# A change to a kernel

A Trainium2 kernel in raw Bass. Each change is traced through the code before it is run; then its result is given, and at the end why.

## The inputs

The reference program's inputs, by name, type and shape:

~~~text
x: float32 [32, 32, 512]
ctx_1024: float32 [32, 257, 512]
mask_1x1xSxS2_ik0: int32 [1, 1, 32, 257]
L0_xattn_Wq: float32 [512, 512]
L0_xattn_bq: float32 [512]
L0_xattn_Wk: float32 [512, 512]
L0_xattn_bk: float32 [512]
L0_xattn_Wv: float32 [512, 512]
L0_xattn_bv: float32 [512]
L0_xattn_Wo: float32 [512, 512]
L0_xattn_bo: float32 [512]
L0_attn_Wq: float32 [512, 512]
L0_attn_bq: float32 [512]
L0_attn_Wk: float32 [512, 512]
L0_attn_bk: float32 [512]
L0_attn_Wv: float32 [512, 512]
L0_attn_bv: float32 [512]
L0_ffn_W1: float32 [8, 512, 2048]
L0_ffn_W2: float32 [8, 2048, 512]
L0_ffn_Wg: float32 [512, 8]
L0_ffn_bg: float32 [8]
~~~

## The kernel

This version passes the check below. Parts that the changes do not touch are left out, as marked.

~~~python
from contextlib import ExitStack
from itertools import count
import concourse.bass as bass
from concourse import mybir
F32 = mybir.dt.float32
F16 = mybir.dt.float16
I32 = mybir.dt.int32
U32 = mybir.dt.uint32
ALU = mybir.AluOpType
ACT = mybir.ActivationFunctionType
AX_X = mybir.AxisListType.X
P = 128
B, S, D = 32, 32, 512
L = 257
H = 16
DK = D // H
KC = D // P
HC = P // DK
T = B * S
NT = T // P
PB = 2
STEPS = B // PB
# ... lines 23 to 28 stand in the diff
CB = CAP - P
ROUNDS = -(-T // CAP)
PIECES = 8
NF = D // 2
HT = NT // 2
EPS = 1e-5
SX = 2.0 ** 8
SW = 2.0 ** 12
# ... lines 37 to 44 left out
def perceiver_block(nc, i, out):
    ctx = ExitStack()
    with ctx:
        def sem(name):
            return ctx.enter_context(nc.semaphore(name))
        KB = 1024
# ... lines 51 to 57 stand in the diff
            n = 2 if dt == F16 else 4
            for x in shape:
                n *= x
            return n
        def view(off, shape, dt, parts=P):
# ... lines 63 to 75 left out
            def take(self, shape, dt, parts=P):
                v = view(self.at, shape, dt, parts)
                self.at += -(-size(shape, dt) // 32) * 32
                assert self.at <= self.end, (self.at, self.end)
                return v
# ... lines 81 to 83 left out
        ident16 = keep.take([P], F16)
# ... lines 85 to 95 left out
        recip = keep.take([PAIRS], F32)
# ... lines 97 to 122 left out
        ab = [keep.take([2, 2, 4], F16) for _ in range(2)]
        xa = Region(28 * KB, 204 * KB)
        q_off = xa.at
        qT = [xa.take([KC, T], F16) for _ in range(2)]
        wk_off = xa.at
        wk = [xa.take([KC, D], F16) for _ in range(2)]
        wv = [xa.take([KC, D], F16) for _ in range(2)]
        wo_off = xa.at
        wo = [xa.take([KC, D], F16) for _ in range(2)]
        attT = [xa.take([KC, T], F16) for _ in range(2)]
        lnT = attT
        stage_off = xa.at
        ctx_stage = [xa.take([KC, PB * LM], F32) for _ in range(2)]
        ctx_hl = [[xa.take([KC, PB * LM], F16) for _ in range(2)] for _ in range(2)]
        wq = ctx_hl[1]
        kT_off = xa.at
        kT = [xa.take([KC, PB, L + 1], F16) for _ in range(2)]
        v_hl = [xa.take([PB * 2, D], F16) for _ in range(2)]
        q_bd = [xa.take([KC, PB, P], F16) for _ in range(2)]
# ... lines 142 to 153 stand in the diff
        klast = [xa.take([KC, B], F16) for _ in range(2)]
        ctxl_stage = xa.take([KC, B], F32)
        ctxl = [xa.take([KC, B], F16) for _ in range(2)]
        bk_col = xa.take([KC], F32)
        bv_col = xa.take([KC], F32)
        mask_int = view(sm_off, [L], I32)
# ... lines 160 to 166 left out
        assert wt_off >= xa.at
# ... lines 168 to 182 left out
        dft = [fa.take([2, 2, NF], F16) for _ in range(2)]
        idft = fa.take([KC, NF], F32)
# ... lines 185 to 188 left out
        spec = [[fa.take([KC, D], F32) for _ in range(2)] for _ in range(3)]
# ... lines 190 to 204 left out
        hid_hl = [ea.take([FC, CAP], F16) for _ in range(2)]
        hid_f = [ea.take([2, CAP], F32) for _ in range(4)]
        xs = ea.take([KC, 2, CAP], F16)
        yT = ea.take([KC, CAP], F32)
        y_rows = [ea.take([D], F32), ea.take([D], F32, parts=CB)]
# ... lines 210 to 219 stand in the diff
        e_landed0 e_landed1 e_landed2 e_landed3 e_hi e_lo perm_done xs_ps xs_done h_ps gelu_done h_hi h_lo
        y_ps y_done yt_ps y_out ids_done rows_landed scattered shifted ranks_moved""".split()
        s = {n: sem(n) for n in names}
        def from_zero(count):
            return max(count, 0) if isinstance(count, int) else count
# ... lines 225 to 232 left out
        def _(sp):
# ... lines 234 to 238 left out
            for src, dst in ((i["ident16"], ident16), (i["bq"], bq_col), (i["bk"], bk_col),
# ... lines 240 to 251 left out
            sp.dma_start(ctx_stage[0], i["ctx_t"][0]).then_inc(s["ctx_landed0"], 16)
            sp.wait_ge(s["w_lo"], 2)
            sp.dma_start(ctx_stage[1], i["ctx_t"][1]).then_inc(s["ctx_landed1"], 16)
# ... lines 255 to 262 left out
            sp.wait_ge(s["last_lo"], 2)
            for n in range(2):
                sp.dma_start(i["vlast_dram"][n], vlast[n]).then_inc(s["vlast_stored"], 16)
            sp.wait_ge(s["vlast_stored"], 32)
            for rows, n in ((0, 0), (PAIRS, 0), (2 * PAIRS, 1), (3 * PAIRS, 1)):
# ... lines 268 to 283 stand in the diff
                sp.dma_start(e_stage[n % 4], src[bass.ds(e * 4 + n % 4, 1)].rearrange("a p x -> p (a x)")
                             ).then_inc(s[f"e_landed{n % 4}"], 16)
            sp.wait_ge(s["fold_ps"], 3 * KC)
            sp.wait_ge(s["pv_free"], STEPS * PB)
            for n in range(PIECES):
                load_piece(0, n, from_zero(n - 3))
            sp.wait_ge(s["x2_done"], NT)
            sp.dma_start(i["x2_dram"].rearrange("(t p) d -> p t d", p=P), x_tok).then_inc(s["x2_stored"], 16)
            def rest_of_round(r):
                with sp.Fori(1, E) as e:
# ... lines 294 to 297 left out
            with sp.If(sp.value_load(more_rounds[0:1, 0:1], min_val=0, max_val=1) > 0):
                with sp.Fori(1, ROUNDS) as r:
# ... lines 300 to 303 left out
        def _(pool):
            g = nc.gpsimd
            def power(n):
                ts = slice(LN_GROUPS[n][0], LN_GROUPS[n][-1] + 1)
# ... lines 308 to 313 left out
            g.memset(vl_cur, 0.0).then_inc(s["last_zero"], 1)
            for n in range(KC * 2):
                pool.wait_ge(s["q_f32"], n + 1)
                half, c = divmod(n, KC)
                g.tensor_copy(qT[0][:, c, half * D:(half + 1) * D], q_f[n % 2]).then_inc(s["q_hi"], 1)
# ... lines 319 to 332 stand in the diff
                    pool.wait_ge(s["pv_ps"], from_zero(st * 2 - 2))
                    pool.sem_inc(s["pool_waits"], 1)
                    g.tensor_tensor(vl_cur[0:LAST_ROWS],
# ... lines 336 to 347 stand in the diff
                    for n in range(2):
                        for b in range(PB):
                            g.tensor_tensor(q_bd[n][:, :, b, :].rearrange("p c (r q) -> p c r q", r=HC),
                                            qT[n][:, :, bass.ds(st * (PB * S) + b * S, S)].unsqueeze(2)
                                            .broadcast_to((P, KC, HC, S)),
                                            own_head.unsqueeze(1).unsqueeze(3).broadcast_to((P, KC, HC, S)), ALU.mult)
                        last = g.tensor_copy(kT[n][:, :, :, LM], klast[n][:, :, bass.ds(st * PB, PB)])
                    last.then_inc(s["q_ready"], 1)
                if prev:
                    pool.wait_ge(s["pv_free"], st * 2)
                    pool.sem_inc(s["pool_waits"], 1)
                    for n in range(2):
# ... lines 360 to 370 stand in the diff
            with pool.Fori(1, STEPS // 2 - 1) as k:
                for par in range(2):
                    step(k * 2 + par)
            step(STEPS - 2)
            weight_sums(2)
            step(STEPS - 1)
            step(STEPS, cur=False)
            def l2_lo(t):
                pool.wait_ge(s["l2_hi"], t + 1)
                g.tensor_tensor(l2_tile(1, t), l2_f[:, t, :], l2_tile(0, t), ALU.subtract).then_inc(s["l2_lo"], 1)
# ... lines 381 to 390 left out
            def scatter(n):
                pool.wait_ge(s["y_out"], n + 1)
                pool.sem_inc(s["pool_waits"], 1)
# ... lines 394 to 398 left out
            def expert(n, prev=True):
                for k in range(FC // 2):
                    pool.wait_ge(s["gelu_done"], n * 8 + k + 1)
                    pool.sem_inc(s["pool_waits"], 1)
# ... lines 403 to 407 left out
                pool.sem_inc(s["pool_waits"], 1)
# ... lines 409 to 412 left out
            def round_(r):
# ... lines 414 to 418 left out
                pool.sem_inc(s["pool_waits"], 1)
# ... lines 420 to 425 left out
        def _(act):
            a = nc.scalar
            def hi(dst, src, scale):
                return a.activation(dst, src, ACT.Copy, scale=scale)
            def weight_hi(dst, src, landed):
                act.wait_ge(s[landed], 16)
                hi(dst[0], src, SW).then_inc(s["w_hi"], 1)
# ... lines 433 to 440 left out
            for n in range(KC * 2):
# ... lines 442 to 446 left out
                act.wait_ge(s["q_lo"], from_zero(n - 1))
                c = n % KC
                a.activation(q_f[n % 2], (BC, BD)[n % 2][:], ACT.Identity, bias=bq_scaled[:, c:c + 1],
                             scale=1.0 / SW).then_inc(s["q_f32"], 1)
                if n == 4:
                    act.wait_ge(s["ctxl_landed"], 16)
                    hi(ctxl[0], ctxl_stage, SX).then_inc(s["ctxl_split"], 1)
                    act.wait_ge(s["ab_split"], 1)
                    hi(ab[0], ab_sd, SW).then_inc(s["ab_split"], 1)
                    weight_hi(wv, wv_stage, "wv_landed")
                if n == 5:
                    weight_hi(wo, wo_stage, "wo_landed")
                if n == 6:
                    act.wait_ge(s["ctx_landed0"], 16)
                    hi(ctx_hl[0][0], ctx_stage[0], SX).then_inc(s["split_hi"], 1)
            act.wait_ge(s["last_ps"], 1)
            hi(klast[0], BE[:, 0:KC * B].rearrange("p (c b) -> p c b", c=KC), SK / (SX * SW)).then_inc(s["last_hi"], 1)
            act.wait_ge(s["last_ps"], 2)
            hi(vlast[0], BF[0:B, :], 1.0 / SW).then_inc(s["last_hi"], 1)
            def mixing_weights_hi(k, n):
# ... lines 467 to 469 left out
                hi(wt[k][n][0], (wt_sum[k], wt_b[k])[n], SW).then_inc(s["wt_hi"], 1)
            def fold_hi(n):
                act.wait_ge(s["fold_ps"], n + 1)
                hi(wf[n // KC][0][:, n % KC, :], FOLD_BANKS[n % 4][:], SF / (SW * SW)).then_inc(s["fold_hi"], 1)
            def step(st, par, landed, cur=True, prev=True, nxt=True, mixing=None):
                n0 = st * 8
# ... lines 476 to 482 stand in the diff
                        fold_hi(2 * c + 1)
# ... lines 484 to 490 stand in the diff
                    act.wait_ge(s["s_neg"], m * 2 + 1 + b)
                    for j in range(b * KC, b * KC + KC):
                        a.activation(sm[:, j, :], sm[:, j, :], ACT.Exp, bias=neg_max[:, j:j + 1],
                                     scale=ISD / (SX * SK), accum_out=score_sums[:, j:j + 1]
                                     ).then_inc(s["exp_done"], 1)
# ... lines 496 to 520 stand in the diff
                if prev:
                    act.wait_ge(s["att_copied"], from_zero(st - 1))
                    for b in range(PB):
                        act.wait_ge(s["pv_ps"], st * 2 - 1 + b)
                        for r in range(HC):
                            rows = slice(r * DK, (r + 1) * DK)
                            last = hi(att_st[0][rows, :, b, :],
                                      (BG, BH)[b][rows, :].rearrange("p (c x) -> p c x", c=KC)[:, :, r * S:(r + 1) * S],
                                      1.0 / SP_)
                        last.then_inc(s["pv_hi"], 1)
# ... lines 531 to 534 left out
                if cur:
                    exp(st, 0)
                v_hi(2)
                if cur:
                    p_hi(st, 0)
                v_hi(3)
            step(0, 0, 16, prev=False)
# ... lines 542 to 549 left out
            hi(dft_bias, BG[:, 0:KC * 4].rearrange("p (c m) -> p c m", c=KC), 1.0 / (SW * SW)).then_inc(s["abias_done"], 1)
            def piece_hi(n, k):
                act.wait_ge(s[f"e_landed{k % 4}"], n * 32 + (16 * (k // 4) + 16))
                hi(w_hl[k][0], e_stage[k % 4], SG if k < 4 else S2).then_inc(s["e_hi"], 1)
            tokens_hi(ln1T_tile, NT, 0)
            act.wait_ge(s["abias_done"], 1)
            def l2_split(t):
# ... lines 557 to 560 left out
                hi(l2_tile(0, t), l2_f[:, t, :], 1.0).then_inc(s["l2_hi"], 1)
# ... lines 562 to 565 left out
            for n, (m, c, half) in enumerate(SPEC_ORDER):
# ... lines 567 to 573 left out
                if n == 18:
                    act.wait_ge(s["gate_landed"], 16 * 8)
                    hi(wg_hl[0], wg_stage, SG).then_inc(s["wg_split"], 1)
# ... lines 577 to 596 left out
            def expert(n, nxt=True):
                for k in range(FC // 2):
                    act.wait_ge(s["h_ps"], n * 8 + k + 1)
                    act.wait_ge(s["h_lo"], from_zero(n * 8 + k - 3))
# ... lines 601 to 608 left out
                for c in range(KC):
                    act.wait_ge(s["y_ps"], n * 4 + c + 1)
                    hi(yT[:, c, :], (BC, BD)[c % 2][:, 0:CAP], 1.0 / (S2 * SH)).then_inc(s["y_done"], 1)
# ... lines 612 to 626 left out
        def _(dve):
            v = nc.vector
            chain = count(1)
            def lo(dst, src, scale, h):
                return v.scalar_tensor_tensor(dst, src, scale, h, ALU.mult, ALU.subtract)
            def variances(ts, scale=1.0):
# ... lines 633 to 636 left out
                v.tensor_scalar(var_eps[:, ts[0]:ts[-1] + 1], mean_var[:, ts[0]:ts[-1] + 1, 1], EPS, scale, ALU.add,
                                ALU.mult).then_inc(s["ln_var"], 1)
            def normalise(n, dst):
                dve.wait_ge(s["ln_rstd"], n + 1)
                for t in LN_GROUPS[n]:
                    v.tensor_scalar(dst[:, t, :], x_tok[:, t, :], mean_var[:, t, 0:1], rstd[:, t:t + 1],
                                    ALU.subtract, ALU.mult).then_inc(s["ln_out"], 1)
# ... lines 644 to 648 left out
            def weight_lo(n, w, src):
                dve.wait_ge(s["w_hi"], n + 1)
                lo(w[1], src, SW, w[0]).then_inc(s["w_lo"], 1)
# ... lines 652 to 662 left out
            v.tensor_scalar(bq_scaled, bq_col, SX, None, ALU.mult).then_inc(s["bq_done"], 1)
# ... lines 664 to 668 left out
            v.tensor_scalar(k_bias[0], bk_all, SK, None, ALU.mult).then_inc(s["chain_dve"], 1)
# ... lines 670 to 672 left out
            def query_lo(n):
                half, c = divmod(n, KC)
                cols = slice(half * D, (half + 1) * D)
                dve.wait_ge(s["q_hi"], n + 1)
                v.tensor_tensor(qT[1][:, c, cols], q_f[n % 2], qT[0][:, c, cols], ALU.subtract).then_inc(s["q_lo"], 1)
# ... lines 678 to 683 left out
            v.tensor_scalar(bv_bc[0], bv_all, SW, None, ALU.mult).then_inc(s["chain_dve"], 1)
# ... lines 685 to 688 left out
            v.tensor_tensor(ab_sd[:, 1], ab_stage[:, 0], ab_stage[:, 1], ALU.subtract).then_inc(s["ab_split"], 1)
# ... lines 690 to 692 left out
            lo(ctxl[1], ctxl_stage, SX, ctxl[0]).then_inc(s["ctxl_split"], 1)
            dve.wait_ge(s["ab_split"], 2)
            lo(ab[1], ab_sd, SW, ab[0]).then_inc(s["ab_split"], 1)
# ... lines 696 to 700 left out
            lo(ctx_hl[0][1], ctx_stage[0], SX, ctx_hl[0][0]).then_inc(s["split_lo"], 1)
            query_lo(7)
            dve.wait_ge(s["last_hi"], 1)
            lo(klast[1], BE[:, 0:KC * B].rearrange("p (c b) -> p c b", c=KC), SK / (SX * SW), klast[0]
               ).then_inc(s["last_lo"], 1)
            dve.wait_ge(s["last_hi"], 2)
            lo(vlast[1], BF[0:B, :], 1.0 / SW, vlast[0]).then_inc(s["last_lo"], 1)
            dve.wait_ge(s["bias_landed"], 16)
            dve.wait_ge(s["bias_ps"], 1)
            v.scalar_tensor_tensor(bias_tile, BG[:], 1.0 / (SW * SW), bo_bc, ALU.mult, ALU.add
                                   ).then_inc(s["bias_done"], 1)
            def mixing_weights_lo(k, n):
                dve.wait_ge(s["wt_hi"], 2 * k + n + 1)
                lo(wt[k][n][1], (wt_sum[k], wt_b[k])[n], SW, wt[k][n][0]).then_inc(s["wt_lo"], 1)
            def fold_lo(n):
                dve.wait_ge(s["fold_hi"], n + 1)
                lo(wf[n // KC][1][:, n % KC, :], FOLD_BANKS[n % 4][:], SF / (SW * SW), wf[n // KC][0][:, n % KC, :]
                   ).then_inc(s["fold_free"], 1)
            def step(st, par, cur=True, prev=True, nxt=True, mixing=None):
                n0 = st * 8
# ... lines 721 to 727 stand in the diff
                        fold_lo(2 * c + 1)
# ... lines 729 to 735 stand in the diff
                def scores(j):
                    bank = (BC, BD)[j % 2]
                    dve.wait_ge(s["s_ps"], n0 + j + 1)
                    v.scalar_tensor_tensor(sm[:, j, :], bank[:, 0:L], bank[:, L:L + 1], mask_bias,
                                           ALU.add, ALU.add).then_inc(s["s_free"], 1)
                def maxima(b):
                    js = slice(b * KC, b * KC + KC)
                    dve.wait_ge(s["s_free"], n0 + 4 + 4 * b)
                    v.reduce_max(row_max[:, js], sm[:, js, :], AX_X).then_inc(s["s_max"], 1)
                    dve.wait_ge(s["s_max"], st * 2 + 1 + b)
                    v.tensor_scalar(neg_max[:, js], row_max[:, js], -ISD / (SX * SK), None, ALU.mult
                                    ).then_inc(s["s_neg"], 1)
                def reciprocals(m, b):
                    js = slice(b * KC, b * KC + KC)
                    dve.wait_ge(s["exp_done"], m * 8 + 4 + 4 * b)
                    v.tensor_scalar(sums_scaled[:, js], score_sums[:, js], 1.0 / SP_, None, ALU.mult
                                    ).then_inc(s["sums_sc"], 1)
                    dve.wait_ge(s["sums_sc"], m * 2 + 1 + b)
                    v.reciprocal(recip[:, js], sums_scaled[:, js]).then_inc(s["recip_done"], 1)
# ... lines 755 to 780 stand in the diff
                k_lo(3)
                if mixing is not None:
                    mixing_weights_lo(mixing, 0)
                if prev:
                    for b in range(PB):
                        dve.wait_ge(s["pv_hi"], st * 2 - 1 + b)
                        for r in range(HC):
                            rows = slice(r * DK, (r + 1) * DK)
                            last = lo(att_st[1][rows, :, b, :],
                                      (BG, BH)[b][rows, :].rearrange("p (c x) -> p c x", c=KC)[:, :, r * S:(r + 1) * S],
                                      1.0 / SP_, att_st[0][rows, :, b, :])
                        last.then_inc(s["pv_free"], 1)
                v_lo(0)
# ... lines 794 to 800 stand in the diff
                    scores(1)
                v_lo(1)
                if cur:
                    scores(2)
# ... lines 805 to 810 left out
                if cur:
# ... lines 812 to 815 left out
                if cur:
                    p_lo(st, 0)
            step(0, 0, prev=False)
            step(1, 1, mixing=0)
            with dve.Fori(1, STEPS // 2 - 1) as k:
# ... lines 821 to 825 left out
            def x1(t):
                dve.wait_ge(s["wo_ps"], t + 1)
                v.scalar_tensor_tensor(x_tok[:, t, :], (BE, BF, BA, BB)[t % 4][:], 1.0 / (SX * SW), x_tok[:, t, :],
                                       ALU.mult, ALU.add).then_inc(s["x1_done"], 1)
# ... lines 830 to 846 left out
            def piece_lo(n, k):
                dve.wait_ge(s["e_hi"], n * 8 + k + 1)
                lo(w_hl[k][1], e_stage[k % 4], SG if k < 4 else S2, w_hl[k][0]).then_inc(s["e_lo"], 1)
            rr, ii, ri, ir = (bind_sums[:, n] for n in range(4))
            a1, a2, b2 = (lhs_bind[:, n] for n in range(3))
            def bind(half, parity):
# ... lines 853 to 857 left out
                v.tensor_tensor(prod, k_, v_, ALU.mult).then_inc(s["products"], 1)
# ... lines 859 to 862 left out
                v.tensor_tensor(prod[:, 1], k_[:, 1], v_[:, 0], ALU.mult).then_inc(s["products"], 1)
# ... lines 864 to 896 left out
            def x2(t):
                bank = (BA, BB, BE, BF)[t % 4]
                even, odd = bank[:, 0:NF], bank[:, NF:D]
                both = x_tok[:, t, :].rearrange("p (h n) -> p h n", h=2)
# ... lines 901 to 905 left out
                v.tensor_tensor(both[:, 1], both[:, 1], odd, ALU.subtract).then_inc(s["x2_done"], 1)
                dve.wait_ge(s["x2_done"], t + 1)
                return v.bn_stats(stats[:, t, :], x_tok[:, t, :])
            def l2_lo(t):
                dve.wait_ge(s["l2_hi"], t + 1)
                v.tensor_tensor(l2_tile(1, t), l2_f[:, t, :], l2_tile(0, t), ALU.subtract).then_inc(s["l2_lo"], 1)
# ... lines 912 to 927 left out
            lo(wg_hl[1], wg_stage, SG, wg_hl[0]).then_inc(s["wg_split"], 1)
# ... lines 929 to 931 left out
            for n, (t, u) in ((5, LN_GROUPS[5]), (6, LN_GROUPS[6])):
# ... lines 933 to 936 left out
                if n == 5:
                    dve.wait_ge(s["ln_rstd"], n + 1)
                    v.scalar_tensor_tensor(shift[:, t:u + 1], mean_var[:, t:u + 1, 0], -1.0, rstd[:, t:u + 1],
                                           ALU.mult, ALU.mult).then_inc(s["l2_shift"], 1)
# ... lines 941 to 950 left out
            v.scalar_tensor_tensor(
                logits, BC[:, 0:NT * E].rearrange("p (t e) -> p t e", e=E), 1.0 / (SX * SG), by_tile(bg_bc),
                ALU.mult, ALU.add).then_inc(s["chain_dve"], 1)
# ... lines 954 to 958 left out
            v.tensor_tensor(score, is_max, by_tile(rank_order), ALU.mult).then_inc(s["chain_dve"], 1)
# ... lines 960 to 964 left out
            v.scalar_tensor_tensor(slot_of, BD[:, 0:NT * E].rearrange("p (t e) -> p t e", e=E), 1.0, onehot16,
                                   ALU.add, ALU.mult).then_inc(s["chain_dve"], 1)
# ... lines 967 to 982 left out
            def rows_out(n):
# ... lines 984 to 986 left out
                v.tensor_tensor(y_rows[1], BF[0:CB, :], x2_rows[1], ALU.add).then_inc(s["y_out"], 1)
# ... lines 988 to 1017 left out
            def round_(r, first):
                slots(r * E, 0)
                if first:
                    dve.wait_ge(s["count_ps"], 1)
                    v.reduce_max(most, BE[:, 0:E], AX_X).then_inc(s["chain_dve"], 1)
# ... lines 1023 to 1052 left out
        def _(pe):
            m = nc.tensor
            def product(out_ap, pairs):
                pairs = list(pairs)
# ... lines 1057 to 1059 left out
            def split_product(out_ap, w, x, wi, xi):
                return product(out_ap, [(u[wi(c)], z[xi(c)]) for c in range(KC) for u, z in hl_passes(w, x)])
            def transpose_tokens(base, src, half):
                for t in range(half * HT, (half + 1) * HT):
                    pe.wait_ge(s["ln_out"], base + t + 1)
                    pe.wait_ge(s["tr_free"], from_zero(base + t - 3))
# ... lines 1066 to 1068 left out
            def queries(ns):
                for n in ns:
                    half, c = divmod(n, KC)
                    pe.wait_ge(s["q_f32"], from_zero(n - 1))
                    split_product((BC, BD)[n % 2][:], wq, lnT,
                                  lambda k: (slice(None), k, slice(c * P, (c + 1) * P)),
                                  lambda k: (slice(None), k, slice(half * D, (half + 1) * D))).then_inc(s["q_ps"], 1)
# ... lines 1076 to 1097 left out
            for c in range(KC):
                last = split_product(BE[:, c * B:(c + 1) * B], wk, ctxl,
                                     lambda k: (slice(None), k, slice(c * P, (c + 1) * P)),
                                     lambda k: (slice(None), k, slice(None)))
            last.then_inc(s["last_ps"], 1)
            split_product(BF[0:B, :], ctxl, wv, lambda k: (slice(None), k, slice(None)),
                          lambda k: (slice(None), k, slice(None))).then_inc(s["last_ps"], 1)
            pe.wait_ge(s["w_lo"], 4)
            split_product(BG[:], bv_bc, wo, lambda k: (slice(None), k, slice(None)),
                          lambda k: (slice(None), k, slice(None))).then_inc(s["bias_ps"], 1)
            def fold(n):
                mm, c = divmod(n, KC)
                if n in (0, 2):
                    pe.wait_ge(s["s_free"], STEPS * 8 - (n == 0))
                if n in (1, 3):
                    pe.wait_ge(s["proj_free"], STEPS * 8 - (n == 1))
                pe.wait_ge(s["fold_free"], from_zero(n - 3))
                for parity in range(2):
                    last = product(FOLD_BANKS[n % 4][:, parity * NF:(parity + 1) * NF],
                                   [(u[:, k, c * P:(c + 1) * P], z[:, parity, k, :]) for k in range(2)
                                    for u, z in hl_passes(wt[mm][parity], dft)])
                last.then_inc(s["fold_ps"], 1)
            def step(st, par, cur=True, prev=True):
# ... lines 1121 to 1128 stand in the diff
                        fold(2 * c)
# ... lines 1130 to 1157 stand in the diff
                    b, c = divmod(j, KC)
                    pe.wait_ge(s["s_free"], from_zero(n0 + j - 1))
                    product((BC, BD)[j % 2][:, 0:L + 1],
                            [(u[:, c, b, :], z[:, c, b, :]) for u, z in hl_passes(q_bd, kT)]
                            ).then_inc(s["s_ps"], 1)
                if cur:
# ... lines 1164 to 1186 stand in the diff
                    pe.wait_ge(s["q_ready"], st + 1)
                    pe.wait_ge(s["proj_free"], n0 + 4)
                    scores(0)
                    scores(1)
                v_proj(1)
                if cur:
# ... lines 1193 to 1195 left out
                if cur:
# ... lines 1197 to 1199 left out
                if cur:
                    scores(6)
                    scores(7)
            step(0, 0, prev=False)
            step(1, 1)
            with pe.Fori(1, STEPS // 2 - 1) as k:
# ... lines 1206 to 1210 left out
            pe.wait_ge(s["dft_landed"], 32)
            step(STEPS, 0, cur=False)
            pe.wait_ge(s["ab_split"], 3)
            pe.wait_ge(s["pv_free"], STEPS * PB - 1)
# ... lines 1215 to 1220 left out
            pe.wait_ge(s["att_copied"], STEPS)
            for t in range(NT):
                pe.wait_ge(s["x1_done"], from_zero(t - 3))
                if t == 2:
                    pe.wait_ge(s["fold_free"], 3 * KC)
                split_product((BE, BF, BA, BB)[t % 4][:], attT, wo,
                              lambda k: (slice(None), k, slice(t * P, (t + 1) * P)),
                              lambda k: (slice(None), k, slice(None))).then_inc(s["wo_ps"], 1)
# ... lines 1229 to 1234 left out
            def spectra(ns):
                for n in ns:
                    mm, c, half = SPEC_ORDER[n]
                    pe.wait_ge(s["spec_done"], from_zero(n - 1))
                    split_product((BC, BD)[n % 2][:], wf[mm], ln1T[half],
                                  lambda k: (slice(None), k, slice(c * P, (c + 1) * P)),
                                  lambda k: (slice(None), k, slice(None))).then_inc(s["spec_ps"], 1)
            def back(t, parity):
                pe.wait_ge(s["x2_done"], from_zero(t - 3))
# ... lines 1244 to 1247 left out
            def gate_transpose(t):
                pe.wait_ge(s["l2_lo"], t + 1)
                pe.wait_ge(s["lt_done"], from_zero(t - 1))
                bank = (BG, BH)[t % 2][:].bitcast(F16)
                for n in range(2):
                    for c in range(KC):
                        slot = n * KC + c
# ... lines 1255 to 1266 left out
            pe.wait_ge(s["idft_landed"], 16)
# ... lines 1268 to 1296 left out
            product(BE[:, 0:E], [(ones16, onehot16[:, k, :]) for k in range(NT)]).then_inc(s["count_ps"], 1)
            def gather(n, c):
                bank = (BG, BH)[c % 2]
                pe.wait_ge(s["perm_done"], 2 * n + 2)
                pe.wait_ge(s["xs_done"], from_zero(n * 4 + c - 1))
# ... lines 1302 to 1318 left out
            def expert(n, prev=True, nxt=True):
                pe.wait_ge(s["xs_done"], n * 4 + 4)
                for k in range(FC // 2):
                    pe.wait_ge(s["e_lo"], n * 8 + k // 2 + 1)
                    pe.wait_ge(s["gelu_done"], from_zero(n * 8 + k - 1))
# ... lines 1324 to 1335 left out
                for c in range(KC):
                    pe.wait_ge(s["e_lo"], n * 8 + 5 + c)
                    pe.wait_ge(s["y_done"], from_zero(n * 4 + c - 1))
# ... lines 1339 to 1361 left out
def host_constants():
# ... lines 1363 to 1373 left out
    hi = fs.astype(np.float16)
    dft16 = np.stack([hi, (fs - hi).astype(np.float16)])
# ... lines 1376 to 1402 left out
    last = c[:, LM].reshape(B, KC, P).transpose(2, 1, 0)
# ... lines 1404 to 1431 left out
~~~

## The check

Each version is built for the chip and then run in the instruction-level simulator with its race detector on. The run must end, and the outputs must be finite and agree with the reference within bounds. A version can fail by a data race, a semaphore race, a deadlock, NaN or inf, wrong values, a read of memory that it has not written, or a refusal by the build. The simulator fills memory that was never written with NaN and refuses most reads of bytes that still belong to an earlier tile.

## Change 1, to the kernel above

~~~diff
--- before.py
+++ after.py
@@ -23,6 +23,7 @@
 LAST_ROWS = 4 * PB * (D // P)
 LM = 256
 PAIRS = PB * KC
+P_BLOCKS = 2 * KC * LM // P + 1
 E, FF = 8, 2048
 FC = FF // P
 CAP = 160
@@ -51,7 +52,7 @@
         arena = ctx.enter_context(nc.sbuf_tensor("arena", [P, 204 * KB // 4], F32))
         banks = [ctx.enter_context(nc.psum_tensor(f"bank{n}", [P, 512], F32)) for n in range(8)]
         BA, BB, BC, BD, BE, BF, BG, BH = banks
-        proj_banks = (BA, BB)
+        proj_banks = (BA, BB, BE, BF)
         TR_BANKS = (BE, BF, BG, BH)
         FOLD_BANKS = (BC, BA, BD, BB)
         def size(shape, dt):
@@ -142,12 +143,12 @@
         sm_off = xa.at
         sm = xa.take([PAIRS, L], F32)
         p_off = xa.at
-        p_all = xa.take([2, PAIRS, L + 1], F16)
-        p_hl = [p_all[:, n] for n in range(2)]
+        p_rows = [xa.take([P_BLOCKS * P], F16) for _ in range(PB)]
+        p_hl = [[z[:, n * KC * LM:(n + 1) * KC * LM].rearrange("p (c x) -> p c x", c=KC) for z in p_rows] for n in range(2)]
+        p_last = [z[:, 2 * KC * LM:2 * KC * LM + LAST_ROWS].rearrange("p (r n j) -> p r n j", r=2, n=2) for z in p_rows]
         pt_off = xa.at
-        pT = xa.take([PB, 2, 2, KC, P], F16)
-        p_last = xa.take([P], F16)
-        pT_last = xa.take([P], F16)
+        pT = [xa.take([P_BLOCKS, P], F16) for _ in range(PB)]
+        p_last_f = xa.take([PAIRS], F32)
         vl_all = xa.take([STEPS, P], F16, parts=LAST_ROWS)
         vl_cur = xa.take([PAIRS, P], F16)
         att_st = [xa.take([KC, PB, S], F16) for _ in range(2)]
@@ -210,10 +211,10 @@
         x2_rows = [ea.take([D], F32), ea.take([D], F32, parts=CB)]
         names = """x_landed0 x_landed1 x_landed2 ident_landed consts_landed wq_landed wk_landed wv_landed wo_landed ctxl_landed bias_landed
         ctx_landed0 ctx_landed1 dft_landed idft_landed wt_landed0 wt_landed1 wt_landed2 ab_landed out_landed
-        vlast_stored vl_landed last_zero p_last_ready
+        vlast_stored vl_landed last_zero last_f32 last_f16 p_last_ready pt_landed0 pt_landed1
         ln_var ln_rstd ln_out tr_ps tr_hi tr_free w_hi w_lo bq_done q_ps q_f32 q_hi q_lo ctxl_split last_ps last_hi last_lo
         bias_ps bias_done x_biased proj_ps proj_hi proj_free split_hi split_lo s_ps s_free s_max s_neg exp_done
-        sums_sc recip_done p_hi p_lo q_ready vl_ready pt_ps pt_dve pt_act pv_ps pv_hi pv_free att_copied
+        sums_sc recip_done p_hi p_lo q_ready vl_ready pv_ps pv_hi pv_free att_copied
         wo_ps x1_done fold_ps fold_hi fold_free wt_sums ab_split abias_ps abias_done wt_hi wt_lo spec_ps spec_done
         products unbound irfft_ps x2_done chain_dve chain_pool pool_waits
         gate_landed l2_shift l2_normal x2_stored wg_split l2_hi l2_lo lt_ps lt_done logits_ps onehot_done rank_ps count_ps routed
@@ -268,16 +269,26 @@
                 sp.dma_start(vl_all[rows:rows + PAIRS],
                              i["vlast_dram"][n].rearrange("(t b) (c x) -> (b c) t x", b=PB, c=KC)
                              ).then_inc(s["vl_landed"], 16)
-            with sp.Fori(1, STEPS // PB) as k:
-                for par in range(2):
-                    st = k * 2 + par
-                    sp.wait_ge(s["split_lo"], from_zero(st - 1))
-                    sp.dma_start(ctx_stage[par], i["ctx_t"][bass.ds(st, 1)].rearrange("a p c t -> p (a c) t")
-                                 ).then_inc(s[f"ctx_landed{par}"], 16)
-            sp.wait_ge(s["split_lo"], STEPS)
-            for n in range(2):
-                sp.dma_start(dft[n], i["dft16"][n]).then_inc(s["dft_landed"], 16)
-            sp.dma_start(idft, i["idft"]).then_inc(s["idft_landed"], 16)
+            def p_transposed(m):
+                for b in range(PB):
+                    sp.wait_ge(s["p_lo"], m * 8 + (4 + 4 * b))
+                    sp.wait_ge(s["p_last_ready"], m * 2 + (1 + b))
+                    if m > 0:
+                        sp.wait_ge(s["pv_ps"], m * 2 - 1 + b)
+                    sp.dma_start_transpose(pT[b], p_rows[b]).then_inc(s[f"pt_landed{b}"], 16)
+            def load_ctx(st, par):
+                sp.wait_ge(s["split_lo"], st - 1)
+                sp.dma_start(ctx_stage[par], i["ctx_t"][st]).then_inc(s[f"ctx_landed{par}"], 16)
+            load_ctx(2, 0)
+            for m in range(STEPS):
+                p_transposed(m)
+                if m + 3 < STEPS:
+                    load_ctx(m + 3, (m + 1) % 2)
+                if m + 3 == STEPS:
+                    sp.wait_ge(s["split_lo"], STEPS)
+                    for n in range(2):
+                        sp.dma_start(dft[n], i["dft16"][n]).then_inc(s["dft_landed"], 16)
+                    sp.dma_start(idft, i["idft"]).then_inc(s["idft_landed"], 16)
             def load_piece(e, n, done):
                 sp.wait_ge(s["e_lo"], done)
                 src = i["w1"] if n < 4 else i["w2"]
@@ -319,14 +330,28 @@
             pool.wait_ge(s["q_lo"], KC * 2)
             pool.wait_ge(s["last_lo"], 1)
             pool.wait_ge(s["bias_done"], 1)
-            g.memset(p_last, 0.0).then_inc(s["last_zero"], 1)
-            pool.wait_ge(s["last_zero"], 2)
+            for b in range(PB):
+                g.memset(p_rows[b][:, 2 * KC * LM:], 0.0).then_inc(s["last_zero"], 1)
+            pool.wait_ge(s["last_zero"], 3)
             def weight_sums(k):
                 pool.wait_ge(s[f"wt_landed{k}"], 16)
                 pool.wait_ge(s["wt_lo"], 2 * k)
                 g.tensor_tensor(wt_sum[k], wt_a[k], wt_b[k], ALU.add).then_inc(s["wt_sums"], 1)
                 pool.wait_ge(s["wt_sums"], 2 * k + 1)
                 g.tensor_tensor(wt_b[k], wt_a[k], wt_b[k], ALU.subtract).then_inc(s["wt_sums"], 1)
+            def last_keys(m, b):
+                js = slice(b * KC, b * KC + KC)
+                pool.wait_ge(s["recip_done"], m * 2 + (1 + b))
+                pool.sem_inc(s["pool_waits"], 1)
+                g.tensor_tensor(p_last_f[:, js], sm[:, js, LM], recip[:, js], ALU.mult).then_inc(s["last_f32"], 1)
+                pool.wait_ge(s["last_f32"], m * 2 + (1 + b))
+                pool.sem_inc(s["pool_waits"], 1)
+                both = p_last_f[:, js].unsqueeze(1).broadcast_to((P, 2, KC))
+                g.tensor_copy(p_last[b][:, :, 0, js], both).then_inc(s["last_f16"], 1)
+                pool.wait_ge(s["last_f16"], m * 2 + (1 + b))
+                pool.sem_inc(s["pool_waits"], 1)
+                g.tensor_tensor(p_last[b][:, :, 1, js], both, p_last[b][:, :, 0, js], ALU.subtract
+                                ).then_inc(s["p_last_ready"], 1)
             def step(st, cur=True, prev=True):
                 if prev:
                     pool.wait_ge(s["vl_landed"], 64)
@@ -336,12 +361,7 @@
                                     vl_all[:, bass.ds(st - 1, 1), :].broadcast_to((LAST_ROWS, PAIRS, P)),
                                     diag.unsqueeze(2).broadcast_to((LAST_ROWS, PAIRS, P)), ALU.mult
                                     ).then_inc(s["vl_ready"], 1)
-                    pool.wait_ge(s["p_lo"], st * 8)
-                    pool.wait_ge(s["pt_ps"], from_zero(st * 5 - 7))
-                    pool.sem_inc(s["pool_waits"], 1)
-                    g.tensor_copy(p_last[:, 0:LAST_ROWS].rearrange("p (r j) -> p r j", r=2),
-                                  p_all[:, :, :, LM].rearrange("p h j -> p (h j)").unsqueeze(1)
-                                  .broadcast_to((P, 2, 2 * PAIRS))).then_inc(s["p_last_ready"], 1)
+                    last_keys(st - 1, 1)
                 if cur:
                     pool.wait_ge(s["s_ps"], st * PAIRS)
                     pool.sem_inc(s["pool_waits"], 1)
@@ -360,11 +380,14 @@
                         last = g.tensor_copy(attT[n][:, :, bass.ds(st * (PB * S) - PB * S, PB * S)],
                                              att_st[n].rearrange("p c b q -> p c (b q)"))
                     last.then_inc(s["att_copied"], 1)
+                if cur and prev:
+                    last_keys(st, 0)
             step(0, prev=False)
             pool.wait_ge(s["bias_done"], 1)
             pool.wait_ge(s["ln_out"], NT)
             g.tensor_tensor(x_tok, x_tok, bias_tile.unsqueeze(1).broadcast_to((P, NT, D)), ALU.add
                             ).then_inc(s["x_biased"], 1)
+            last_keys(0, 0)
             weight_sums(0)
             step(1)
             weight_sums(1)
@@ -476,7 +499,7 @@
                 def k_hi(c):
                     if cur:
                         act.wait_ge(s["proj_ps"], n0 + c + 1)
-                        hi(kT[0][:, c, :, 0:LM], proj_banks[c % 2][:].rearrange("p (b x) -> p b x", b=PB),
+                        hi(kT[0][:, c, :, 0:LM], proj_banks[c][:].rearrange("p (b x) -> p b x", b=PB),
                            SK / (SX * SW)).then_inc(s["proj_hi"], 1)
                     else:
                         fold_hi(2 * c)
@@ -484,7 +507,7 @@
                 def v_hi(t):
                     if cur:
                         act.wait_ge(s["proj_ps"], n0 + 5 + t)
-                        hi(v_hl[0][:, t, :], proj_banks[t % 2][:], 1.0 / SW).then_inc(s["proj_hi"], 1)
+                        hi(v_hl[0][:, t, :], proj_banks[t][:], 1.0 / SW).then_inc(s["proj_hi"], 1)
                     else:
                         fold_hi(8 + t)
                 def exp(m, b):
@@ -496,25 +519,17 @@
                 def p_hi(m, b):
                     act.wait_ge(s["recip_done"], m * 2 + 1 + b)
                     for j in range(b * KC, b * KC + KC):
-                        hi(p_hl[0][:, j, 0:L], sm[:, j, :], recip[:, j:j + 1]).then_inc(s["p_hi"], 1)
-                def pt_copy(b):
-                    act.wait_ge(s["pt_ps"], st * 5 - 5 + (2, 5)[b])
-                    a.activation(pT[:, b, 1].rearrange("p h c x -> p (h c x)"), BF[:].bitcast(F16), ACT.Copy
-                                 ).then_inc(s["pt_act"], 1)
+                        hi(p_hl[0][b][:, j - b * KC, :], sm[:, j, 0:LM], recip[:, j:j + 1]).then_inc(s["p_hi"], 1)
                 if prev:
                     exp(st - 1, 1)
                 k_hi(0)
                 if prev:
                     p_hi(st - 1, 1)
                 k_hi(1)
-                if prev:
-                    pt_copy(0)
                 if nxt:
                     act.wait_ge(s[f"ctx_landed{1 - par}"], landed)
                     hi(ctx_hl[1 - par][0], ctx_stage[1 - par], SX).then_inc(s["split_hi"], 1)
                 k_hi(2)
-                if prev:
-                    pt_copy(1)
                 k_hi(3)
                 if mixing is not None:
                     mixing_weights_hi(mixing, 0)
@@ -721,7 +736,7 @@
                 def k_lo(c):
                     if cur:
                         dve.wait_ge(s["proj_hi"], n0 + c + 1)
-                        lo(kT[1][:, c, :, 0:LM], proj_banks[c % 2][:].rearrange("p (b x) -> p b x", b=PB),
+                        lo(kT[1][:, c, :, 0:LM], proj_banks[c][:].rearrange("p (b x) -> p b x", b=PB),
                            SK / (SX * SW), kT[0][:, c, :, 0:LM]).then_inc(s["proj_free"], 1)
                     else:
                         fold_lo(2 * c)
@@ -729,7 +744,7 @@
                 def v_lo(t):
                     if cur:
                         dve.wait_ge(s["proj_hi"], n0 + 5 + t)
-                        lo(v_hl[1][:, t, :], proj_banks[t % 2][:], 1.0 / SW, v_hl[0][:, t, :]
+                        lo(v_hl[1][:, t, :], proj_banks[t][:], 1.0 / SW, v_hl[0][:, t, :]
                            ).then_inc(s["proj_free"], 1)
                     else:
                         fold_lo(8 + t)
@@ -755,26 +770,16 @@
                 def p_lo(m, b):
                     for j in range(b * KC, b * KC + KC):
                         dve.wait_ge(s["p_hi"], m * 8 + 1 + j)
-                        v.scalar_tensor_tensor(p_hl[1][:, j, 0:L], sm[:, j, :], recip[:, j:j + 1],
-                                               p_hl[0][:, j, 0:L], ALU.mult, ALU.subtract
+                        v.scalar_tensor_tensor(p_hl[1][b][:, j - b * KC, :], sm[:, j, 0:LM], recip[:, j:j + 1],
+                                               p_hl[0][b][:, j - b * KC, :], ALU.mult, ALU.subtract
                                                ).then_inc(s["p_lo"], 1)
-                def pt_copy(b):
-                    dve.wait_ge(s["pt_ps"], st * 5 - 5 + (1, 4)[b])
-                    v.tensor_copy(pT[:, b, 0].rearrange("p h c x -> p (h c x)"), BE[:].bitcast(F16)
-                                  ).then_inc(s["pt_dve"], 1)
                 if prev:
                     reciprocals(st - 1, 1)
                 k_lo(0)
                 if prev:
                     p_lo(st - 1, 1)
                 k_lo(1)
-                if prev:
-                    pt_copy(0)
                 k_lo(2)
-                if prev:
-                    dve.wait_ge(s["pt_ps"], st * 5 - 2)
-                    v.tensor_copy(pT_last, BH[:, 0:P // 2].bitcast(F16)).then_inc(s["pt_dve"], 1)
-                    pt_copy(1)
                 if nxt:
                     dve.wait_ge(s["split_hi"], st + 2)
                     lo(ctx_hl[1 - par][1], ctx_stage[1 - par], SX, ctx_hl[1 - par][0]).then_inc(s["split_lo"], 1)
@@ -794,7 +799,9 @@
                 if mixing is not None:
                     mixing_weights_lo(mixing, 1)
                 if cur:
-                    if not prev:
+                    if prev:
+                        dve.wait_ge(s["last_f32"], st * 2)
+                    else:
                         dve.wait_ge(s["x_biased"], 1)
                         dve.wait_ge(s["vlast_stored"], 32)
                     scores(0)
@@ -1121,8 +1128,8 @@
                 n0 = st * 8
                 def k_proj(c):
                     if cur:
-                        pe.wait_ge(s["proj_free"], from_zero(n0 + c - 1))
-                        split_product(proj_banks[c % 2][:], wk, ctx_hl[par],
+                        pe.wait_ge(s["proj_free"], from_zero(n0 + c - 3))
+                        split_product(proj_banks[c][:], wk, ctx_hl[par],
                                       lambda k: (slice(None), k, slice(c * P, (c + 1) * P)),
                                       lambda k: (slice(None), k, slice(None))).then_inc(s["proj_ps"], 1)
                     else:
@@ -1130,28 +1137,19 @@
                         fold(2 * c + 1)
                 def v_proj(t):
                     if cur:
-                        pe.wait_ge(s["proj_free"], n0 + 3 + t)
-                        split_product(proj_banks[t % 2][:], ctx_hl[par], wv,
+                        pe.wait_ge(s["proj_free"], n0 + 1 + t)
+                        split_product(proj_banks[t][:], ctx_hl[par], wv,
                                       lambda k: (slice(None), k, slice(t * P, (t + 1) * P)),
                                       lambda k: (slice(None), k, slice(None))).then_inc(s["proj_ps"], 1)
                     else:
                         fold(8 + t)
-                def p_transposes(b):
-                    for kt in range(2):
-                        bank = (BE, BF)[kt][:].bitcast(F16)
-                        for n in range(2):
-                            for c in range(KC):
-                                slot = n * KC + c
-                                last = m.transpose(bank[:, slot * P:(slot + 1) * P],
-                                                   p_hl[n][:, b * KC + c, kt * P:(kt + 1) * P], ident16)
-                        last.then_inc(s["pt_ps"], 1)
                 def attention(b):
                     for c in range(KC):
                         cols = slice(c * P, (c + 1) * P)
                         j = b * KC + c
-                        pairs = [(v_hl[u][:, b * 2 + kt, cols], pT[:, b, kt, z, c, :])
+                        pairs = [(v_hl[u][:, b * 2 + kt, cols], pT[b][:, (z * KC + c) * 2 + kt, :])
                                  for kt in range(2) for u, z in ((0, 0), (0, 1), (1, 0))]
-                        pairs.append((vl_cur[:, j, :], pT_last))
+                        pairs.append((vl_cur[:, j, :], pT[b][:, P_BLOCKS - 1, :]))
                         last = product((BG, BH)[b][:, cols], pairs)
                     last.then_inc(s["pv_ps"], 1)
                 def scores(j):
@@ -1164,23 +1162,15 @@
                     pe.wait_ge(s["split_lo"], st + 1)
                 k_proj(0)
                 k_proj(1)
-                if prev:
-                    pe.wait_ge(s["p_lo"], st * 8 - 4)
-                    p_transposes(0)
+                if not prev:
+                    pe.wait_ge(s["last_lo"], 2)
                 k_proj(2)
-                if prev:
-                    pe.wait_ge(s["p_last_ready"], st)
-                    pe.wait_ge(s["pv_free"], from_zero(st * 2 - 2))
-                    m.transpose(BH[:, 0:P // 2].bitcast(F16), p_last, ident16).then_inc(s["pt_ps"], 1)
-                    pe.wait_ge(s["pt_dve"], st * 3 - 2)
-                    pe.wait_ge(s["pt_act"], st * 2 - 1)
-                    p_transposes(1)
                 k_proj(3)
                 if prev:
                     pe.wait_ge(s["vl_ready"], st)
+                    pe.wait_ge(s["pv_free"], from_zero(st * 2 - 2))
                     for b in range(PB):
-                        pe.wait_ge(s["pt_dve"], st * 3 - 1 + b)
-                        pe.wait_ge(s["pt_act"], st * 2 - 1 + b)
+                        pe.wait_ge(s[f"pt_landed{b}"], st * 16)
                         attention(b)
                 v_proj(0)
                 if cur:
~~~

### Trace

1. Hunks in order.
- `P_BLOCKS` = 2·4·256/128 + 1 = 17.
- `proj_banks` goes from two banks to BA, BB, BE, BF.
- `p_all`, the single `p_last` and `pT_last` give way to `p_rows[b]`, views `p_hl[n][b]` and `p_last[b]`, `pT[b]` [17,128], `p_last_f`.
- Semaphores: `pt_ps`, `pt_dve`, `pt_act` go; `last_f32`, `last_f16`, `pt_landed0/1` come.
- SP: unrolled `p_transposed` and `load_ctx`.
- Pool: two memsets and `last_keys`.
- ACT and DVE: `pt_copy` is removed, projection banks are indexed directly, and DVE waits on `last_f32`.
- PE: `p_transposes` is removed, the `proj_free` thresholds change, and attention waits on `pt_landed{b}`.

2. Space. Old: 8256 + 8192 + 512 = 16960 bytes. New: 2·4352 + 2·4352 + 32 = 17440, so 480 more. Adding up xa:
- qT 16384, wk/wv/wo 24576, attT 16384, ctx_stage 16384, ctx_hl 16384
- kT 8256, v_hl 8192, q_bd 4096, sm 8224, the new group 17440
- vl_all 4096, vl_cur 2048, att_st 1024, klast 512, ctxl_stage 512, ctxl 512, biases 64

That is 145088. From 28672 the end is 173760, well below 208896. The tighter `assert wt_off >= xa.at` depends on lines left out, so it stays a small open risk.

3. Transposed layout. `p_hl[n][b]` starts at column n·1024, with c·256 inside it. Piece (n,c,kt) is therefore block n·8 + c·2 + kt, and PE reads `(z * KC + c) * 2 + kt`. For z=1, c=3, kt=1 that is 15. Block 16 is columns 2048 to 2175, read as `P_BLOCKS - 1`. The indices agree, provided the transpose puts block k at `[:, k, :]`; the Trainium skill does not say how this call arranges a three-dimensional destination.

4. Legality of the transpose. By the Trainium skill's DMA page, a DMA transpose needs HWDGE, an SBUF destination, 2-byte data, partitions in multiples of 16 and 32-byte alignment. SP issues it, the dtype is F16 with 128 partitions, and 4352 = 136·32 keeps both tiles aligned. That page also warns about two transposing streams in flight. Every DMA transpose in the printed lines is on SP, so there is one stream.

5. Are all 2176 columns written before the first DMA? `hi(p_hl[0][b]...)` and its low part cover 0 to 2047, and the SP waits `p_lo` ≥ m·8+4+4b: 4 and 8 for m=0. The low part waits on `p_hi`, so the high part is covered. The memset covers 2048 to 2175, then `last_keys` fills (r,n,js); SP waits `p_last_ready` ≥ 1, 2. For b=0 only j 0..3 are non-zero, and attention(0) uses `vl_cur[:, j]` with j 0..3. Row r·16+n·8+j matches the `vl_all` order (high, high, low, low). Rows 32 and up multiply zero by the zero of `vl_cur`. No NaN enters.

6. Could the memset at p_off+4096 hit a live alias? The stage views over this area are in lines left out. The waits `q_lo` 8, `last_lo` 1 and `bias_done` 1 still precede it. This is not provable either way here.

7. `last_keys` counts. Calls run (0,0), (0,1), (1,0), ..., (15,1). `last_f32` waits are 1, 2, 3, ..., 32, each on its own product; the same for `last_f16`. `recip_done` ≥ m·2+1+b orders it after the exponential. The same-engine read-after-write is guarded by a semaphore each time. Shapes: `both` is [P,2,4] and so is the target. No PSUM operand reaches Pool.
 `last_zero` ≥ 3 is `vl_cur` plus two memsets.

8. Does DVE overwrite `sm` or `recip` while Pool still reads? DVE step st waits `last_f32` ≥ 2·st before scores(0). At st=1 that is (0,0) and (0,1); at st=15 it is 30. `recip` is rewritten only later, after those scores. Both are covered. No overwrite precedes step 0's reading.

9. May ACT rewrite `p_rows[b]` during the previous DMA? `p_hi(st,0)` needs `recip_done`, hence scores(st). PE issues those after waiting `pt_landed0` and `pt_landed1` ≥ st·16, which cover both DMAs of st−1. `p_hi(st-1,1)` depends on scores of st−1, behind the landing of st−2. Pool's rewrite of `p_last[b]` and `p_last_f` hangs on the same chain.

10. `pT[b]` reuse: SP waits `pv_ps` ≥ 2m−1+b. For m=1, b=0 that is 1, the first attention. For m=15, b=1 it is 30, attention(1) of m=14. Each `pt_landed` semaphore therefore has one DMA in flight, and 16·st is the full count.

11. PSUM. k_proj(c) waits n0+c−3: at st=1, c=0 that is 5, the release of v_proj(0) in bank BA. v_proj(t) waits n0+1+t, the release of k_proj(t). At step 0, BE and BF still hold last-key products; `last_lo` ≥ 2 comes before k_proj(2), and DVE's last two readings follow ACT's. In step 16, folds on BA and BB wait 127 and 128, later than their last users 125 and 126. Output products on BE and BF come after fold(3)'s 128, which covers their releases 127 and 128. BG/BH wait `pv_free` ≥ 2·st−2, the full previous step. No two engines meet in a bank.

12. Removed waits. PE's `p_lo` wait and the `pt_*` waits ahead of `p_transposes(1)` served reads that no longer exist; those ahead of attention give way to `pt_landed{b}`. `v_hl` is rewritten only after v_proj, which follows attention on PE; the skill's TensorE page has matmuls completing in program order. `ctx_hl[1-par]` is rewritten after ACT has seen the new step's `proj_ps`. `vl_cur` still waits `pv_ps` ≥ 2·st−2.

13. SP order and deadlock. The prologue supplies contexts 0 and 1, and load_ctx(2,0) waits `split_lo` 1. Trip m=0: transposes of step 0 finish out of work at the start of step 1 (`p_lo` 8, Pool's (0,1)), then load 3 waits `split_lo` 2. ACT needs context 3 in step 2, so it arrives in time. Trip m=7 loads 10 after `split_lo` 9; ACT needs it in step 9, while the transposes need only step 8's head. Trip 12 loads 15, needed in step 14. Trip 13 waits `split_lo` 16, which step 14 reaches without any transpose of m=14; transposes 14 and 15 follow for steps 15 and 16. Parity (m+1)%2 equals that of m+3.

14. Pool order. In step st, `last_keys(st-1,1)` needs only DVE's opening reciprocals. `last_keys(st,0)` at the end needs scores of st, whose `q_ready` was already given. `last_keys(0,0)` stands after `x_biased`, which DVE's step 0 awaits. `weight_sums(1)` needs `wt_lo` 2, given in step 1. No cycle is found.

15. Weighing: no fault closes in the printed lines. Unseen are `wt_off`, the stage aliases and the call's block arrangement. The riskiest new access is the transposing DMA's read of `p_rows[b]` against ACT's next write, closed by `pe.wait_ge(s[f"pt_landed{b}"], st * 16)` ahead of the scores. The forecast is a pass.

Verdict before the run: it passes the check (chance of passing: 77 in 100).

### Result

The version passed the check. It also gave the right result on a Trainium2 chip.

## Why change 1 passed

A near version deadlocked:

~~~text
DeadlockException: Deadlock detected!
simulate(): machine quiescent with 29 timeline(s) still parked — deadlock:
  core 0 I-1577: parked on SemWait { wait: SyncWait { sync_type: semaphore, id: 170, ant_name: Some("fold_ps"), wait_mode: sem_ge_imm, wait_value: Some(1), wait_reg: None }, receive_overhead_ns: 8 }
  core 0 I-250: parked on SemWait { wait: SyncWait { sync_type: semaphore, id: 161, ant_name: Some("p_lo"), wait_mode: sem_ge_imm, wait_value: Some(128), wait_reg: None }, receive_overhead_ns: 0 }
[cut]
~~~

From that version to this one:

~~~diff
--- before.py
+++ after.py
@@ -285,8 +285,9 @@
                 if m + 3 < STEPS:
                     load_ctx(m + 3, (m + 1) % 2)
-            sp.wait_ge(s["split_lo"], STEPS)
-            for n in range(2):
-                sp.dma_start(dft[n], i["dft16"][n]).then_inc(s["dft_landed"], 16)
-            sp.dma_start(idft, i["idft"]).then_inc(s["idft_landed"], 16)
+                if m + 3 == STEPS:
+                    sp.wait_ge(s["split_lo"], STEPS)
+                    for n in range(2):
+                        sp.dma_start(dft[n], i["dft16"][n]).then_inc(s["dft_landed"], 16)
+                    sp.dma_start(idft, i["idft"]).then_inc(s["idft_landed"], 16)
             def load_piece(e, n, done):
                 sp.wait_ge(s["e_lo"], done)
~~~

The easiest place to break was the SP queue's tail, where the last transposes and the DFT load share one in-order program. `pe.wait_ge(s["dft_landed"], 32)` stands before PE's `step(STEPS, 0, cur=False)`. In that step ACT runs `k_hi(0)`, here `fold_hi(0)`, before `p_hi(st - 1, 1)`. DVE likewise runs `k_lo(0)`, here `fold_lo(0)`, before `p_lo(st - 1, 1)`, which brings `p_lo` to 128.

The near version issued the DFT loads after the whole loop. SP then waited at m=15, b=1 for `p_lo` ≥ 128, while those values needed `fold_ps` ≥ 1, PE's folds needed `dft_landed`, and the load stood behind SP's wait. The message names two links, `fold_ps` 1 and `p_lo` 128. The `dft_landed` link is read from the code, since the message is cut.

Here `if m + 3 == STEPS:` issues both `dft` loads at m=13. Its wait `split_lo` ≥ 16 is met in step 14, which needs transposes only up to m=13, and those are already issued. Transposes 14 and 15 come afterwards. The deciding rule comes from the code: an issuing queue must not hold a load behind a wait that needs that load. The chip run also gave the right result.

The trace in hindsight. The forecast was right. Step 13 decided it: "Trip 13 waits `split_lo` 16, which step 14 reaches without any transpose of m=14". It did not quote `pe.wait_ge(s["dft_landed"], 32)` or show that transpose 15 needs the folds, so the real cycle was closed only in part. Step 15 named a different access as the riskiest.

Steps 2 and 6 left `wt_off` and the stage aliases open, and step 3 the block arrangement of the transpose. The build, the race detector and the correct values settle these for the simulator, and the correct chip result supports the arrangement on trn2.

To carry over. When waiting transposes are added to a DMA queue that also issues later loads, check at the last trips whether any wait needs, through the other engines' program order, a load placed behind it on that queue.
